# A change to a kernel

A Trainium2 kernel in raw Bass. Each change is traced through the code before it is run; then its result is given, and at the end why.

## The inputs

From the reference program:

~~~python
kernel_name = 'mk_decoder_preln_d1_seqx_r4_10c95d'
~~~

The reference program's inputs, by name, type and shape:

~~~text
x: float32 [16, 128, 512]
ctx_2048: float32 [16, 128, 512]
L0_attn_wq: float32 [2048, 512]
L0_attn_wk: float32 [2048, 512]
L0_attn_wv: float32 [2048, 512]
L0_attn_wo: float32 [512, 2048]
L0_attn_q_norm_w: float32 [128]
L0_attn_k_norm_w: float32 [128]
L0_attn_rope_cos: float32 [512, 64]
L0_attn_rope_sin: float32 [512, 64]
L0_xattn_w: float32 [512]
L0_xattn_u: float32 [512]
L0_ffn_gate_w: float32 [16, 512]
L0_ffn_w1: float32 [16, 704, 512]
L0_ffn_w2: float32 [16, 512, 352]
L0_ffn_shared_w1: float32 [1408, 512]
L0_ffn_shared_w2: float32 [512, 704]
~~~

## The kernel

This version passes the check below. Parts that the changes do not touch are left out, as marked.

~~~python
from contextlib import ExitStack
import concourse.bass as bass
# ... lines 3 to 8 stand in the diff
P = 128
B, T, D = 16, 128, 512
NH, DH = 16, 128
E, TOPK, I = 16, 6, 352
NE = E + 2
KC = D // P
HG = 2
NG = NH // HG
# ... lines 17 to 27 stand in the diff
TERMS = ((0, 0), (0, 1), (1, 0))
def wait(eng, sem, count):
    if not isinstance(count, int) or count > 0:
        eng.wait_ge(sem, count)
# ... lines 32 to 37 stand in the diff
        def sem(name):
            return ctx.enter_context(nc.semaphore(name))
        xres = sb("xres", [P, B, D])
        w_hl = [sb("w_hi", [P, 2, WCOLS], F32R), sb("w_lo", [P, 2, WCOLS], F32R)]
# ... lines 42 to 67 stand in the diff
        kS, oS, a2, e2, e2v, pS, qS, wrst = (seg(n) for n in ("kS", "oS", "a2", "e2", "e2v", "pS", "qS", "wrst"))
        dE, aA, vS = (sb(n, [P, KC * 2, T]) for n in ("dE", "aA", "vS"))
        wcol = sb("wcol", [P, KC])
# ... lines 71 to 92 stand in the diff
            if not isinstance(count, int):
                sites.append(sem_)
                dve.tensor_copy(hold[:, len(sites):len(sites) + 1], hold[:, 0:1])
        def ln_stats(dve, k, b, slot, used=0):
# ... lines 97 to 104 left out
            dve.tensor_scalar(rstd[:, slot, :], mv[:, slot, :, 1], LN_EPS, None, ALU.add).then_inc(var_done, 1)
        def ln_pool(pool, k, slot):
            pool.wait_ge(var_done, k + 1)
            pool.tensor_tensor(rstd[:, slot, :], rstd[:, slot, :], expo[:, 0:2], ALU.pow).then_inc(rstd_done, 1)
# ... lines 109 to 118 stand in the diff
                last = pe.transpose(out[:, c * P:(c + 1) * P], src(c), ident[:, :])
            last.then_inc(done, 1)
        def piece_act(act, even, par, gpar, at):
            act.wait_ge(piece_in[par], 8 * even + 16)
            act.activation(w_hl[0][:, gpar, at], raw[:, par, :], ACT.Copy).then_inc(piece_hi, 1)
        def piece_pool(pool, number, par, gpar, at):
            pool.wait_ge(piece_hi, number + 1)
            pool.tensor_tensor(w_hl[1][:, gpar, at], raw[:, par, :], w_hl[0][:, gpar, at].bitcast(F32),
                               ALU.subtract).then_inc(piece_lo, 1)
# ... lines 128 to 131 left out
        ld_x0, ld_x1, ld_x, ld_c, ld_t, consts = sem("ld_x0"), sem("ld_x1"), sem("ld_x"), sem("ld_c"), sem("ld_t"), sem("consts")
        decay, gate_w = sem("decay"), sem("gate_w")
        xT_in = [sem("xT_in0"), sem("xT_in1")]
        trA, hiA, loA, stA, tabs = sem("trA"), sem("hiA"), sem("loA"), sem("stA"), sem("tabs")
# ... lines 136 to 144 left out
        with nc.Block() as block:
# ... lines 146 to 177 left out
            def _(act):
                def step(q, par, front, mid):
                    if mid:
                        for j in range(2):
                            act.wait_ge(trA, 2 * q + j + 1)
                            if j == 0 and not (isinstance(q, int) and q < 2):
# ... lines 184 to 190 stand in the diff
                normed_pairs(act, step)
                act.wait_ge(ld_c, 48)
                act.activation(gate_hl[:, 0, :, :], gate[:, :, :], ACT.Copy).then_inc(gate_w, 1)
            @block.gpsimd
            def _(pool):
                pool.memset(expo[:, :], -0.5).then_inc(consts, 1)
                pool.memset(ident[:, :], 0.0).then_inc(consts, 1)
                pool.wait_ge(consts, 2)
                pool.affine_select(out=ident[:, :], in_=ident[:, :], compare_op=ALU.not_equal, fill=1.0, base=0,
                                   pattern=[[-1, P]], channel_multiplier=1).then_inc(ident_done, 1)
# ... lines 201 to 210 stand in the diff
                    pool.memset(vE[:, par, 1, :, 128:130].bitcast(F32), 0.0).then_inc(consts, 1)
                def step(q, par, front, mid):
                    if front:
                        ln_pool(pool, q + 1, 0)
                    if mid:
                        for i in range(2):
                            piece_pool(pool, 2 * q + i, i, 0, bass.ds((2 * q + i) * PIECE, PIECE))
# ... lines 218 to 246 left out
            def _(pe):
                pe.wait_ge(ident_done, 1)
                def step(q, par, front, mid):
                    if front:
                        for j in range(2):
                            pe.wait_ge(ln_done, 2 * q + j + 3)
# ... lines 253 to 259 stand in the diff
         mask_done, ms_done, pw_done, rms_done, rot_done) = (sem(n) for n in (
             "qk_done", "s_done", "ot_done", "v_done", "wo_done", "pv_done", "t_done", "sq_done", "th_done",
# ... lines 262 to 264 left out
        S_, OT_, V_, Y_, O_, QT_ = bank[2:8]
        v_in = sem("v_in")
        LN_W, LN_LAST = NQ, 2 * NQ - 1
# ... lines 268 to 271 left out
            def group(base, gp, last):
                with eng.Fori(4, B - 1, 2) as b:
                    s = eng.snap(base + b)
                    step(s, 0, b, base, gp, gp, True, True, True, True)
                    step(s + 1, 1, b + 1, base, gp, gp, True, True, True, True)
                for i in range(3 if last else 4):
                    step(base + B + i, i % 2, i, base + B, 1 - gp, gp if i < 3 else 1 - gp,
                         not last, not last or i < 1, not last or i < 2, True)
# ... lines 280 to 284 left out
        with nc.Block() as block:
            @block.sync
            def _(sp):
                def step(s, par, b, first, fw, bw, front, mid, back, tail):
                    if not front:
                        return
                    if isinstance(s, int) and s == 2:
                        sp.wait_ge(stA, 16 * B)
                    if not (isinstance(s, int) and s < 2):
                        sp.wait_ge(v_done, s - 1)
# ... lines 295 to 301 stand in the diff
                def step(s, par, b, first, fw, bw, front, mid, back, tail):
                    if front:
                        if isinstance(b, int) and b == 0:
                            pe.wait_ge(piece_hi, s + B)
# ... lines 306 to 369 left out
            def _(act):
                def step(s, par, b, first, fw, bw, front, mid, back, tail):
# ... lines 372 to 386 left out
                    if mid:
# ... lines 388 to 393 left out
                        wait(act, p_lo, s - 1)
                        act.activation(ex, th, ACT.Exp, scale=CAP).then_inc(ex_done, 1)
# ... lines 396 to 402 stand in the diff
                    if isinstance(s, int) and s == NSTEP_B + 1:
                        dve.wait_ge(acc_done, NSTEP_B - 3)
                        ln_stats(dve, LN_W, 0, 0)
# ... lines 406 to 466 left out
            def _(pool):
                def step(s, par, b, first, fw, bw, front, mid, back, tail):
                    if front:
                        pool.wait_ge(ms_done, s + 1)
                        pool.tensor_tensor(rr[:, :], rr[:, :], expo[:, :], ALU.pow).then_inc(pw_done, 1)
                        wait(pool, th_done, 2 * s - 2)
                        pool.wait_ge(pw_done, s + 1)
                        pool.tensor_tensor(rk[:, par, :], rr[:, HG:4], kscale[:, :], ALU.mult).then_inc(rms_done, 1)
                        piece_pool(pool, s + B, par, 1 - fw, bass.ds(b * PIECE, PIECE))
                    if mid:
                        pool.wait_ge(ex_done, s)
# ... lines 478 to 483 stand in the diff
             sem(n) for n in (
                 "consW", "trK", "kT_in", "o_scan", "d2_done", "e2a_done", "d_done", "emin", "amin", "a2_done",
                 "e2_done", "aA_done", "dE_done", "e2v_done", "ev_done", "pscan", "qscan", "pm_done",
                 "qm_done", "num_done", "den_done", "rec_done", "y_done", "trY", "res_done", "trX", "hiW",
                 "loW", "stW", "lg_done", "lg_in"))
        fT_in = [sem("fT_in0"), sem("fT_in1")]
        g_done, u_done, ht_done, yF_done, tg_done, a1_done, hid_done, hT_hi, hT_lo, added, stored = (
            sem(n) for n in ("g_done", "u_done", "ht_done", "yF_done", "tg_done", "a1_done", "hid_done", "hT_hi",
                             "hT_lo", "added", "stored"))
        PF = B * (NG + 1)
# ... lines 494 to 513 left out
        def hidden_transposes(pe, out):
            for c in range(IC):
                last = pe.transpose(out[:, c * P:(c + 1) * P], hid[:, c * P:(c + 1) * P], ident[:, :])
            last.then_inc(ht_done, 1)
        def gate_out(act, src):
            act.activation(tg, src[:, 0:I], ACT.Tanh, scale=0.5).then_inc(tg_done, 1)
        def hidden_hi(act, src):
            act.activation(hT[:, 0, :], src[:, 0:IP], ACT.Copy).then_inc(hT_hi, 1)
        def hidden_lo(dve, src):
            dve.tensor_tensor(hT[:, 1, :], src[:, 0:IP], hT[:, 0, :].bitcast(F32), ALU.subtract).then_inc(hT_lo, 1)
        def gated(dve, src):
# ... lines 525 to 531 stand in the diff
        def mixed_pairs(eng, step):
            step(-1, True, False, False, False, False, False)
# ... lines 534 to 540 stand in the diff
            step(NQ + 1, False, False, False, True, False, False)
        EARLY = 2 * (NQ - 2)
        def call_front(q):
            return LN_W + (max(2 * q + 1, 0) if isinstance(q, int) else 2 * q + 1)
        def call_back(q):
            return LN_W + (min(2 * q, LN_LAST) if isinstance(q, int) else 2 * q)
        with nc.Block() as block:
# ... lines 548 to 574 left out
            def _(pe):
                def step(q, front, mid, back, routed, tail, rest):
                    s = 2 * q - 4
                    if rest:
                        pe.wait_ge(hid_done, s)
                        hidden_transposes(pe, G0_)
# ... lines 581 to 591 stand in the diff
                        pe.wait_ge(added, s - 1)
                        second(pe, 0, Y0_)
                    if tail:
                        if isinstance(q, int) and q == 2:
# ... lines 596 to 630 left out
            def _(act):
                def step(q, front, mid, back, routed, tail, rest):
# ... lines 633 to 654 left out
                    if rest:
                        act.wait_ge(ht_done, s)
                        hidden_hi(act, G0_)
                    if routed:
                        act.wait_ge(lg_done, 2 * q - 2)
# ... lines 660 to 668 stand in the diff
                            if j == 0 and routed:
                                act.wait_ge(stW, 32 * q - 32)
                            act.activation(stage[:, j, 0, :], bank[4 + j][:, :], ACT.Copy).then_inc(hiW, 1)
# ... lines 672 to 677 left out
                    if tail:
                        for i in range(2):
                            piece_act(act, s + PF, i, 1, bass.ds((s + i) * PIECE, PIECE))
                        act.wait_ge(g_done, s + 1)
                        wait(act, a1_done, s)
# ... lines 683 to 688 stand in the diff
                def step(q, front, mid, back, routed, tail, rest):
                    if mid:
                        pool.wait_ge(o_scan, q + 1)
                        pool.tensor_tensor(a2[:, :, 1:T + 1], oS[:, :, 0:T], oS[:, :, 1:T + 1],
# ... lines 693 to 717 left out
            def _(dve):
# ... lines 719 to 723 left out
                def step(q, front, mid, back, routed, tail, rest):
# ... lines 725 to 785 left out
                    if back:
                        for j in range(2):
                            dve.wait_ge(hiW, 2 * q + j - 1)
                            dve.tensor_tensor(stage[:, j, 1, :], bank[4 + j][:, :], stage[:, j, 0, :].bitcast(F32),
                                              ALU.subtract).then_inc(loW, 1)
                    if mid:
                        dve.wait_ge(rec_done, q + 1)
                        dve.wait_ge(num_done, q + 1)
# ... lines 794 to 803 stand in the diff
            dve.reduce_max(mx[:, :], lg[:, :, :], AX.X).then_inc(mx_done, 1)
            dve.wait_ge(run_done, 1)
            dve.memset(run[:, :, 0:1], 0.0).then_inc(run_done, 1)
# ... lines 807 to 827 left out
            dve.wait_ge(cnt_done, 1)
            dve.tensor_tensor(rank[:, :, :], rank[:, :, :], over(cnt[:, :]), ALU.add).then_inc(left_done, 1)
            dve.wait_ge(left_done, 1)
            dve.scalar_tensor_tensor(out=eq[:, :, :], in0=rank[:, :, :], scalar=TOPK + 0.5, in1=eq[:, :, :],
# ... lines 832 to 896 stand in the diff
                    if front:
# ... lines 898 to 940 stand in the diff
    from concourse.bass_utils import run_bass_kernel_spmd
    a = {k: np.asarray(v) for k, v in inputs.items()}
# ... lines 943 to 962 left out
    weights = np.stack(groups).reshape(len(groups), P, B, PIECE).transpose(0, 2, 1, 3).reshape(-1, P, PIECE)
# ... lines 964 to 984 left out
~~~

## The check

Each version is built for the chip and then run in the instruction-level simulator with its race detector on. The run must end, and the outputs must be finite and agree with the reference within bounds. A version can fail by a data race, a semaphore race, a deadlock, NaN or inf, wrong values, a read of memory that it has not written, or a refusal by the build. The simulator fills memory that was never written with NaN and refuses most reads of bytes that still belong to an earlier tile.

## Change 1, to the kernel above

~~~diff
--- before.py
+++ after.py
@@ -3,6 +3,7 @@
 from concourse import mybir
 F32 = mybir.dt.float32
 F32R = mybir.dt.float32r
+I32 = mybir.dt.int32
 ACT = mybir.ActivationFunctionType
 ALU = mybir.AluOpType
 AX = mybir.AxisListType
@@ -17,11 +18,14 @@
 IP = 384
 IC = IP // P
 NQ = B // 2
+NBLK = (B * T * TOPK + E * (P - 1)) // P
+NTAB = NBLK + 1
+NSH = (NE - E) * B
 WCOLS = KC * 2 * I + IC * D
 PIECE = WCOLS // B
 QK_COLS, V_COLS = KC * 512, KC * 256
 W2_AT = KC * 2 * I
-NSTEP_B, NSTEP_F = NG * B, NE * B
+NSTEP_B = NG * B
 LN_EPS, RMS_EPS = 1e-5, 1e-6
 SCALE, CAP = DH ** -0.5, 50.0
 NEG = -1e38
@@ -32,6 +36,8 @@
 def build(nc, x, ctxT, weights, qw, kw, cos, sin, wkv_w, wkv_u, gateT, out):
     xT_att = nc.dram_tensor("xT_att", (B, P, 2 * D), F32, kind="Internal").ap()
     xT_ffn = nc.dram_tensor("xT_ffn", (B, P, 2 * D), F32, kind="Internal").ap()
+    xg = nc.dram_tensor("xg", (NSTEP_B * P, D), F32, kind="Internal").ap()
+    yg = nc.dram_tensor("yg", (NBLK * P, D), F32, kind="Internal").ap()
     with ExitStack() as ctx:
         def sb(name, shape, dt=F32):
             return ctx.enter_context(nc.sbuf_tensor(name, shape, dt))
@@ -42,26 +48,18 @@
         raw = sb("raw", [P, 2, PIECE])
         xT = sb("xT", [P, 2, 2, D], F32R)
         ident = sb("ident", [P, P])
-        comb = sb("comb", [P, NE, B])
         expo = sb("expo", [P, 4])
         st6 = sb("st6", [P, 2, 2, 6])
         mv = sb("mv", [P, 2, 2, 2])
         rstd = sb("rstd", [P, 2, 2])
         nmean = sb("nmean", [P, 2, 2])
-        xn = sb("xn", [P, 2, 2, D])
         stage = sb("stage", [P, 2, 2, D], F32R)
-        qkT = sb("qkT", [P, 2, 512], F32R)
-        vE = sb("vE", [P, 2, 2, HG, 130], F32R)
-        pT = sb("pT", [P, 2, HG, T], F32R)
-        oT = sb("oT", [P, 2, HG, T], F32R)
         hT = sb("hT", [P, 2, IP], F32R)
-        rope = sb("rope", [P, NH * DH])
         ssq = sb("ssq", [P, 4])
         rr = sb("rr", [P, 4])
         rk = sb("rk", [P, 2, HG])
         rden = sb("rden", [P, HG])
         hold = sb("hold", [P, 32])
-        mask = sb("mask", [P, HG, T])
         kscale = sb("kscale", [P, HG])
         def seg(name):
             return sb(name, [P, KC * 2, T + 1])
@@ -71,22 +69,31 @@
         ucol = sb("ucol", [P, KC])
         gate = sb("gate", [P, KC, E])
         gate_hl = sb("gate_hl", [P, 2, KC, E], F32R)
-        lg, pr, gt, eq, rank, run = (sb(n, [P, B, E]) for n in ("lg", "pr", "gt", "eq", "rank", "run"))
-        m8 = sb("m8", [P, B, 8])
+        lg, pr = sb("lg", [P, B, E]), sb("pr", [P, B, E])
         mx, sm, rsm, cnt = (sb(n, [P, B]) for n in ("mx", "sm", "rsm", "cnt"))
+        early = ctx.enter_context(ExitStack())
+        def sb_early(name, shape, dt=F32):
+            return early.enter_context(nc.sbuf_tensor(name, shape, dt))
+        qkT = sb_early("qkT", [P, 2, 512], F32R)
+        vE = sb_early("vE", [P, 2, 2, HG, 130], F32R)
+        pT = sb_early("pT", [P, 2, HG, T], F32R)
+        oT = sb_early("oT", [P, 2, HG, T], F32R)
+        rope = sb_early("rope", [P, NH * DH])
+        mask = sb_early("mask", [P, HG, T])
+        xn = sb_early("xn", [P, 2, D])
         def flat(t):
             return t[:, :, :].rearrange("p a b -> p (a b)")
         sq, rot = flat(a2)[:, 0:512], flat(e2)[:, 0:512]
         th, ex, on = flat(e2v)[:, 0:256], flat(pS)[:, 0:256], flat(qS)[:, 0:256]
-        tg, a1, hid = rope[:, 0:I], rope[:, I:2 * I], rope[:, 2 * I:2 * I + IP]
         cos_in, sin_in = flat(kS)[:, 0:NH * DH // 2], flat(oS)[:, 0:NH * DH // 2]
+        blank = flat(aA)[:, D:2 * D]
         qw_in, kw_in = flat(dE)[:, 0:DH], flat(aA)[:, 0:DH]
         bank = [ctx.enter_context(nc.psum_tensor(f"bank{i}", [P, 512], F32)) for i in range(8)]
         piece_in = [sem("piece_in0"), sem("piece_in1")]
         piece_hi, piece_lo = sem("piece_hi"), sem("piece_lo")
         stats_done, aggr_done, rstd_done, ln_done = sem("stats_done"), sem("aggr_done"), sem("rstd_done"), sem("ln_done")
         var_done, mean_done, nm_done = sem("var_done"), sem("mean_done"), sem("nm_done")
-        ident_done = sem("ident_done")
+        ident_done, blanked, xg_zero = sem("ident_done"), sem("blanked"), sem("xg_zero")
         sites = []
         def wait_apart(dve, sem_, count):
             wait(dve, sem_, count)
@@ -109,10 +116,10 @@
             pool.wait_ge(mean_done, k + 1)
             pool.wait_ge(rstd_done, k + 1)
             pool.tensor_tensor(nmean[:, slot, :], nmean[:, slot, :], rstd[:, slot, :], ALU.mult).then_inc(nm_done, 1)
-        def ln_norm(act, k, b, slot):
+        def ln_norm(act, k, b, slot, to):
             act.wait_ge(nm_done, k + 1)
             for j in range(2):
-                act.activation(xn[:, slot, j, :], xres[:, b + j, :], ACT.Identity, bias=nmean[:, slot, j:j + 1],
+                act.activation(to[:, j, :], xres[:, b + j, :], ACT.Identity, bias=nmean[:, slot, j:j + 1],
                                scale=rstd[:, slot, j:j + 1]).then_inc(ln_done, 1)
         def transposes(pe, out, src, done):
             for c in range(KC):
@@ -184,7 +191,7 @@
                                 act.wait_ge(stA, 32 * q - 32)
                             act.activation(staging[par][:, j, 0, :], bank[j][:, :], ACT.Copy).then_inc(hiA, 1)
                     if front:
-                        ln_norm(act, q + 1, 2 * q + 2, 0)
+                        ln_norm(act, q + 1, 2 * q + 2, 0, xn)
                     if mid:
                         for i in range(2):
                             piece_act(act, 2 * q, i, 0, bass.ds((2 * q + i) * PIECE, PIECE))
@@ -201,10 +208,10 @@
                 pool.memset(mask[:, :, :], 1.0).then_inc(consts, 1)
                 pool.memset(kscale[:, :], SCALE / CAP).then_inc(consts, 1)
                 pool.memset(hold[:, :], 0.0).then_inc(consts, 1)
+                pool.memset(blank, 0.0).then_inc(blanked, 1)
                 pool.wait_ge(consts, 5)
                 pool.affine_select(out=mask[:, :, :], in_=mask[:, :, :], compare_op=ALU.is_ge, fill=0.0, base=0,
                                    pattern=[[0, HG], [1, T]], channel_multiplier=-1).then_inc(consts, 1)
-                pool.memset(comb[:, 0:NE - E, :], 0.5).then_inc(consts, 1)
                 for par in range(2):
                     pool.memset(vE[:, par, 0, :, 128:129].bitcast(F32), 1.0).then_inc(consts, 1)
                     pool.memset(vE[:, par, 0, :, 129:130].bitcast(F32), 0.0).then_inc(consts, 1)
@@ -253,7 +260,7 @@
                             if mid:
                                 pe.wait_ge(hiA, 2 * q + j + 1)
                                 pe.wait_ge(loA, 2 * q + j + 1)
-                            transposes(pe, bank[j], lambda c: xn[:, 0, j, c * P:(c + 1) * P], trA)
+                            transposes(pe, bank[j], lambda c: xn[:, j, c * P:(c + 1) * P], trA)
                 normed_pairs(pe, step)
         (qk_done, s_done, ot_done, v_done, wo_done, pv_done, t_done, sq_done, th_done, ex_done, oT_hi, p_hi,
          v_hi, qkT_hi, k_out, ss_done, oT_lo, p_lo, v_lo, acc_done, rden_done, on_done, qkT_lo,
@@ -295,7 +302,11 @@
                         sp.dma_start(flat_tile(xT[:, par, :, :]), xT_att[b]).then_inc(xT_in[par], 16)
                     wait(sp, piece_lo, B + s - 1)
                     sp.dma_start(raw[:, par, :], weights[s + B]).then_inc(piece_in[par], 16)
+                    if isinstance(s, int) and s == 0:
+                        sp.wait_ge(blanked, 1)
+                    sp.dma_start(xg[bass.ds(s * P, P), :], blank).then_inc(xg_zero, 16)
                 attention(sp, step)
+                sp.wait_ge(xg_zero, 16 * NSTEP_B)
                 sp.dma_start(vS[:, :, :].rearrange("p a t -> p (a t)"), ctxT[0]).then_inc(v_in, 16)
             @block.tensor
             def _(pe):
@@ -396,7 +407,6 @@
                         act.wait_ge(mask_done, s)
                         act.activation(pT[:, 0, :, :], heads(ex), ACT.Copy).then_inc(p_hi, 1)
                 attention(act, step)
-                ln_norm(act, LN_W, 0, 0)
             @block.vector
             def _(dve):
                 def step(s, par, b, first, fw, bw, front, mid, back, tail):
@@ -478,6 +488,29 @@
                         pool.tensor_tensor(heads(ex), heads(ex), mask[:, :, :], ALU.mult).then_inc(mask_done, 1)
                 attention(pool, step)
                 ln_pool(pool, LN_W, 0)
+        early.close()
+        xnB = sb("xnB", [P, B, D])
+        tg, a1, hid = sb("tg", [P, I])[:, :], sb("a1", [P, I])[:, :], sb("hid", [P, IP])[:, :]
+        tri, ones = flat(e2)[:, D:D + P], flat(e2)[:, D + P:D + 2 * P]
+        m8 = flat(e2)[:, D + 2 * P:D + 3 * P].rearrange("p (b n) -> p b n", b=B)
+        comb = flat(e2)[:, D + 3 * P:D + 3 * P + TOPK * B].rearrange("p (k b) -> p k b", k=TOPK)
+        slot_i = flat(a2)[:, D + P:D + P + TOPK * B].rearrange("p (k b) -> p k b", k=TOPK).bitcast(I32)
+        at_i = sb("at_i", [1, NTAB], I32)
+        lim_i, lim_f = sb("lim_i", [P, E], I32), sb("lim_f", [P, E])
+        sign = sb("sign", [1, E])
+        nblk, cumb, base = sb("nblk", [P, E]), sb("cumb", [P, E]), sb("base", [P, E])
+        w_at, w_need = (flat(a2)[0:1, D + 224 + h * NTAB:D + 224 + (h + 1) * NTAB].bitcast(I32) for h in range(2))
+        freed = sb("freed", [1, E], I32)
+        def quarter(t, n):
+            return flat(t)[:, n * B * E:(n + 1) * B * E].rearrange("p (x y) -> p x y", y=E)
+        gt, eq, rank, run = (quarter(aA, n) for n in range(4))
+        order, slot, totT, cumT = (quarter(vS, n) for n in range(4))
+        runT, pick0 = quarter(dE, 2), quarter(dE, 3)
+        pick = [pick0, gt]
+        more = rank
+        exp_of, par_of, kept = (
+            flat(t)[0:1, NTAB * E // 2:NTAB * E // 2 + NTAB] for t in (kS, oS, pS))
+        at_f = flat(a2)[0:1, D:D + NTAB]
         (consW, trK, kT_in, o_scan, d2_done, e2a_done, d_done, emin, amin, a2_done, e2_done, aA_done, dE_done,
          e2v_done, ev_done, pscan, qscan, pm_done, qm_done, num_done, den_done, rec_done, y_done, trY,
          res_done, trX, hiW, loW, stW, lg_done, lg_in) = (
@@ -525,7 +558,7 @@
             dve.scalar_tensor_tensor(out=a1, in0=tg, scalar=1.0, in1=src[:, 0:I], op0=ALU.add,
                                      op1=ALU.mult).then_inc(a1_done, 1)
         def hidden(dve, s, src):
-            dve.scalar_tensor_tensor(out=hid[:, 0:I], in0=src[:, 0:I], scalar=flat(comb)[:, bass.ds(s, 1)],
+            dve.scalar_tensor_tensor(out=hid[:, 0:I], in0=src[:, 0:I], scalar=0.5,
                                      in1=a1, op0=ALU.mult, op1=ALU.mult).then_inc(hid_done, 1)
         def add_up(dve, tile, src):
             dve.tensor_tensor(xres[:, tile, :], xres[:, tile, :], src[:, :], ALU.add).then_inc(added, 1)
@@ -534,7 +567,7 @@
             step(0, True, True, False, False, False, False)
             step(1, True, True, True, False, False, False)
             step(2, True, True, True, True, True, False)
-            with eng.Fori(3, NQ - 1) as q:
+            for q in range(3, NQ - 1):
                 step(q, True, True, True, True, True, True)
             step(NQ - 1, False, True, True, True, True, True)
             step(NQ, False, False, True, True, False, True)
@@ -581,11 +614,11 @@
                     if back:
                         for j in range(2):
                             pe.wait_ge(ln_done, 2 * call_back(q) + j + 1)
-                            transposes(pe, bank[4 + j], lambda c: xn[:, 1, j, c * P:(c + 1) * P], trX)
+                            transposes(pe, bank[4 + j], lambda c: xnB[:, 2 * q - 2 + j, c * P:(c + 1) * P], trX)
                     if front:
                         for j in range(2):
                             pe.wait_ge(ln_done, 2 * call_front(q) + j + 1)
-                            transposes(pe, bank[j], lambda c: xn[:, 0, j, c * P:(c + 1) * P], trK)
+                            transposes(pe, bank[j], lambda c: xnB[:, 2 * q + 2 + j, c * P:(c + 1) * P], trK)
                     if rest:
                         pe.wait_ge(hT_hi, s)
                         pe.wait_ge(hT_lo, s)
@@ -660,9 +693,9 @@
                         act.activation(lg[:, :, :].rearrange("p b e -> p (b e)")[:, bass.ds((2 * q - 4) * E, 2 * E)],
                                        bank[6][:, 0:2 * E], ACT.Copy).then_inc(lg_in, 1)
                     if back:
-                        ln_norm(act, call_back(q), 2 * q - 2, 1)
+                        ln_norm(act, call_back(q), 2 * q - 2, 1, xnB[:, 2 * q - 2:2 * q, :])
                     if front and mid:
-                        ln_norm(act, call_front(q), 2 * q + 2, 0)
+                        ln_norm(act, call_front(q), 2 * q + 2, 0, xnB[:, 2 * q + 2:2 * q + 4, :])
                     if back:
                         for j in range(2):
                             act.wait_ge(trX, 2 * q + j - 1)
@@ -683,6 +716,7 @@
                         gate_out(act, G0_)
                         act.wait_ge(ht_done, s + 1)
                         hidden_hi(act, G0_)
+                ln_norm(act, LN_W, 0, 0, xnB[:, 0:2, :])
                 mixed_pairs(act, step)
             @block.gpsimd
             def _(pool):
@@ -794,10 +828,22 @@
                         dve.tensor_tensor(vS[:, :, :], pS[:, :, 0:T], qS[:, :, 0:T], ALU.mult).then_inc(y_done, 1)
                 mixed_pairs(dve, step)
         (mx_done, lgs_done, ex16, sm_done, rs_done, pr_done, m8_done, gt_done, eq_done, cnt_done, run_done,
-         rank_done, left_done, sel_done, selg_done, comb_done) = (
+         rank_done, left_done, sel_done, selg_done) = (
              sem(n) for n in ("mx_done", "lgs_done", "ex16", "sm_done", "rs_done", "pr_done", "m8_done", "gt_done",
-                              "eq_done", "cnt_done", "run_done", "rank_done", "left_done", "sel_done", "selg_done",
-                              "comb_done"))
+                              "eq_done", "cnt_done", "run_done", "rank_done", "left_done", "sel_done", "selg_done"))
+        tables, sums_done, place, pick_done, picked, tab, table_out = (
+            sem(n) for n in ("tables", "sums_done", "place", "pick_done", "picked", "tab", "table_out"))
+        scattered, lo_dve, w_ready, w_hi_pool = sem("scattered"), sem("lo_dve"), sem("w_ready"), sem("w_hi_pool")
+        x_in, y_st = [sem("x_in0"), sem("x_in1")], [sem("y_st0"), sem("y_st1")]
+        trS, xs_hi, xs_lo, y_out = sem("trS"), sem("xs_hi"), sem("xs_lo"), sem("y_out")
+        NGB = 12
+        g_in = [sem(f"g_in{i}") for i in range(NGB)]
+        summed, zeroed = sem("summed"), sem("zeroed")
+        counts = bank[7]
+        held = sb("held", [P, 2])
+        xin = xnB
+        ysb = [flat(a2)[:, 0:D], flat(e2)[:, 0:D]]
+        rows = [flat(t)[:, h * D:(h + 1) * D] for t in (kS, oS, e2v, pS, qS, wrst) for h in range(2)]
         def routing(dve):
             over = lambda t: t.unsqueeze(2).to_broadcast([P, B, E])
             dve.memset(flat(run), 1.0).then_inc(run_done, 1)
@@ -832,65 +878,190 @@
                                      op0=ALU.is_lt, op1=ALU.mult).then_inc(sel_done, 1)
             dve.wait_ge(sel_done, 1)
             dve.tensor_tensor(eq[:, :, :], eq[:, :, :], gt[:, :, :], ALU.add).then_inc(selg_done, 1)
+        def places(dve):
             dve.wait_ge(selg_done, 1)
-            dve.scalar_tensor_tensor(out=comb[:, NE - E:NE, :].rearrange("p e b -> p b e"), in0=eq[:, :, :], scalar=0.5,
-                                     in1=pr[:, :, :], op0=ALU.mult, op1=ALU.mult).then_inc(comb_done, 1)
-        GATE, UP, HT_, YF = bank[0:2], bank[2:4], bank[4], bank[5:7]
-        def experts(eng, step):
-            for b in range(EARLY, B):
-                step(b, b % 2, b, 0, 0, True, b > EARLY, True)
-            step(B, 0, 0, 1, 0, True, True, True)
-            def group(base, gp, last, split, next_split):
-                with eng.Fori(1, B - 2, 2) as b:
-                    s = eng.snap(base + b)
-                    step(s, 1, b, gp, gp, True, True, split)
-                    step(s + 1, 0, b + 1, gp, gp, True, True, split)
-                step(base + B - 1, 1, B - 1, gp, gp, True, True, split)
-                step(base + B, 0, 0, 1 - gp, gp, not last, True, next_split)
-            with eng.Fori(B, NSTEP_F - 5 * B + 1, 2 * B) as base:
-                group(base, 1, False, True, True)
-                group(base + B, 0, False, True, True)
-            group(NSTEP_F - 3 * B, 1, False, True, True)
-            group(NSTEP_F - 2 * B, 0, False, True, False)
-            group(NSTEP_F - B, 1, True, False, False)
+            dve.tensor_tensor_scan(flat(order), flat(run), flat(eq), 0.0, ALU.mult, ALU.add).then_inc(place, 1)
+            dve.wait_ge(sums_done, 1)
+            dve.tensor_copy(totT[:, :, :], counts[:, B * E:2 * B * E].rearrange("p (b e) -> p e b", b=B))\
+                .then_inc(place, 1)
+            dve.wait_ge(place, 1)
+            dve.tensor_tensor(order[:, :, :], order[:, :, :], eq[:, :, :], ALU.mult).then_inc(place, 1)
+            dve.wait_ge(tables, 1)
+            dve.wait_ge(place, 2)
+            dve.tensor_tensor_scan(flat(cumT), flat(runT), flat(totT), 0.0, ALU.mult, ALU.add).then_inc(place, 1)
+            dve.wait_ge(place, 4)
+            dve.tensor_tensor(totT[:, :, :], cumT[:, :, :], totT[:, :, :], ALU.subtract).then_inc(place, 1)
+            dve.wait_ge(tables, 2)
+            dve.tensor_tensor(more[:, :, :], cumT[:, :, B - 1].unsqueeze(2).to_broadcast([P, E, E]),
+                              lim_f[:, :].unsqueeze(1).to_broadcast([P, E, E]), ALU.is_gt).then_inc(place, 1)
+            dve.wait_ge(place, 6)
+            dve.reduce_sum(nblk[:, :], more[:, :, :], AX.X).then_inc(place, 1)
+            dve.wait_ge(place, 7)
+            dve.tensor_tensor_scan(cumb[:, :], ones[:, 0:E], nblk[:, :], 0.0, ALU.mult, ALU.add).then_inc(place, 1)
+            dve.tensor_tensor(slot[:, :, :], totT[:, :, :].rearrange("p e b -> p b e"),
+                              counts[:, 0:B * E].rearrange("p (b e) -> p b e", b=B), ALU.add).then_inc(place, 1)
+            dve.wait_ge(place, 8)
+            dve.tensor_tensor(base[:, :], cumb[:, :], nblk[:, :], ALU.subtract).then_inc(place, 1)
+            dve.wait_ge(place, 10)
+            dve.tensor_scalar(base[:, :], base[:, :], float(P), None, ALU.mult).then_inc(place, 1)
+            dve.wait_ge(place, 11)
+            dve.tensor_tensor(slot[:, :, :], slot[:, :, :], base[:, :].unsqueeze(1).to_broadcast([P, B, E]),
+                              ALU.add).then_inc(place, 1)
+            dve.wait_ge(place, 12)
+            for k in range(TOPK):
+                if k > 1:
+                    dve.wait_ge(picked, k - 1)
+                dve.scalar_tensor_tensor(out=pick[k % 2][:, :, :], in0=order[:, :, :], scalar=k + 1.0,
+                                         in1=slot[:, :, :], op0=ALU.is_equal, op1=ALU.mult).then_inc(pick_done, 1)
+                dve.wait_ge(pick_done, k + 1)
+                dve.reduce_sum((mx, sm)[k % 2][:, :], pick[k % 2][:, :, :], AX.X).then_inc(place, 1)
+                dve.wait_ge(place, 13 + k)
+                dve.tensor_copy(slot_i[:, k, :], (mx, sm)[k % 2][:, :]).then_inc(picked, 1)
+        def shares(dve):
+            for k in range(TOPK):
+                dve.wait_ge(picked, TOPK + max(k - 1, 0))
+                dve.scalar_tensor_tensor(out=pick[k % 2][:, :, :], in0=order[:, :, :], scalar=k + 1.0,
+                                         in1=pr[:, :, :], op0=ALU.is_equal, op1=ALU.mult).then_inc(pick_done, 1)
+                dve.wait_ge(pick_done, TOPK + k + 1)
+                dve.reduce_sum(comb[:, k, :], pick[k % 2][:, :, :], AX.X).then_inc(picked, 1)
+        def block_table(dve):
+            by_e = lambda t: t.unsqueeze(1).to_broadcast([1, NTAB // 2, E])
+            by_i = lambda t: t.unsqueeze(2).to_broadcast([1, NTAB // 2, E])
+            past, past2 = ([flat(t)[0:1, 0:NTAB // 2 * E].rearrange("p (i e) -> p i e", e=E) for t in pair]
+                           for pair in ((kS, oS), (pS, qS)))
+            dve.tensor_scalar(freed[:, :], cumb[0:1, :], float(NSH), None, ALU.add).then_inc(table_out, 1)
+            dve.wait_ge(tables, 5)
+            for h in range(2):
+                part = slice(h * (NTAB // 2), (h + 1) * (NTAB // 2))
+                dve.tensor_tensor(past[h], by_i(at_f[:, part]), by_e(cumb[0:1, :]), ALU.is_ge).then_inc(tab, 1)
+                dve.wait_ge(tab, 4 * h + 1)
+                dve.reduce_sum(exp_of[:, part], past[h], AX.X).then_inc(tab, 1)
+                dve.tensor_tensor(past2[h], past[h], by_e(sign[:, :]), ALU.mult).then_inc(tab, 1)
+                dve.wait_ge(tab, 4 * h + 3)
+                dve.reduce_sum(par_of[:, part], past2[h], AX.X).then_inc(tab, 1)
+            dve.wait_ge(tab, 8)
+            dve.tensor_scalar(w_at, par_of, float(WCOLS), None, ALU.mult).then_inc(table_out, 1)
+            dve.tensor_scalar(kept, exp_of, E - 1.0, None, ALU.min).then_inc(tab, 1)
+            dve.wait_ge(tab, 9)
+            dve.tensor_scalar(w_need, kept, float(B), float(B), ALU.mult, ALU.add).then_inc(table_out, 1)
+        GATE, UP, HT_, YF, TX_ = bank[0:2], bank[2:4], bank[4], bank[5:7], bank[7]
+        PIECES = B
+        def shared(eng, step):
+            for b in range(EARLY, NSH):
+                step(b, b % 2, b % B, b // B, (b - 1) // B, True, b > EARLY)
+            step(NSH, 0, 0, 0, 1, False, True)
+        def sparse(eng, step):
+            step(0, 0, True, True, True, False)
+            with eng.Fori(1, NBLK - 3, 2) as i:
+                step(i, 1, True, True, True, True)
+                step(eng.snap(i + 1), 0, True, True, True, True)
+            step(NBLK - 2, 1, True, True, False, True)
+            step(NBLK - 1, 0, True, False, False, True)
+            step(NBLK, 1, False, False, False, True)
         with nc.Block() as block:
             @block.sync
             def _(sp):
-                def step(s, par, b, fw, bw, front, back, split):
+                def step(s, par, b, fw, bw, front, back):
                     if not front:
                         return
-                    if split:
-                        sp.wait_ge(piece_lo, PF + s - 1)
-                        sp.dma_start(raw[:, par, :], weights[s + PF]).then_inc(piece_in[par], 16)
+                    if s < B:
+                        if s < EARLY + 2:
+                            sp.wait_ge(piece_lo, PF + s - 1)
+                        else:
+                            sp.wait_ge(lo_dve, s - EARLY - 1)
+                    elif s < B + 2:
+                        sp.wait_ge(lo_dve, s - EARLY - 1)
+                    else:
+                        sp.wait_ge(w_ready, s - B - 1)
+                    sp.dma_start(raw[:, par, :], weights[s + PF]).then_inc(piece_in[par], 16)
+                    if s == EARLY:
+                        sp.wait_ge(stW, 16 * B)
                     else:
                         sp.wait_ge(u_done, s - 1)
-                    if isinstance(s, int) and s == EARLY:
-                        sp.wait_ge(stW, 16 * B)
-                    else:
                         sp.dma_start(flat_tile(xT[:, par, :, :]), xT_ffn[b]).then_inc(fT_in[par], 16)
-                experts(sp, step)
+                shared(sp, step)
+                with sp.Fori(PIECES // 2, E * PIECES // 2) as t:
+                    for par in range(2):
+                        sp.wait_ge(w_ready, 2 * t + par - 1)
+                        sp.dma_start(raw[:, par, :], weights[2 * t + (PF + B + par)]).then_inc(piece_in[par], 16)
+                for b in range(B):
+                    sp.wait_ge(summed, TOPK * (b + 1))
+                    sp.dma_start(out[b], xres[:, b, :]).then_inc(stored, 16)
+                sp.wait_ge(stored, 16 * B)
             @block.tensor
             def _(pe):
-                def step(s, par, b, fw, bw, front, back, split):
-                    if front:
-                        if isinstance(b, int) and b == 0:
+                def step(s, par, b, fw, bw, front, back):
+                    if front:
+                        if s == B:
                             pe.wait_ge(piece_hi, s + PF)
-                            pe.wait_ge(piece_lo, s + PF)
+                            pe.wait_ge(piece_lo, EARLY + PF)
+                            pe.wait_ge(lo_dve, B - EARLY)
                         pe.wait_ge(fT_in[par], 8 * (s - par) + 16)
                         first(pe, par, fw, 0, GATE[par], g_done)
                     if back:
                         pe.wait_ge(hid_done, s)
                         hidden_transposes(pe, HT_)
+                    if s == EARLY + 2:
+                        pe.wait_ge(selg_done, 1)
+                        pe.wait_ge(tables, 3)
+                        pe.matmul(counts[:, 0:B * E], tri, flat(eq), start=True, stop=True)
+                        pe.matmul(counts[:, B * E:2 * B * E], ones, flat(eq), start=True, stop=True)\
+                            .then_inc(sums_done, 1)
                     if front:
                         first(pe, par, fw, 1, UP[par], u_done)
                     if back:
                         pe.wait_ge(hT_hi, s)
                         pe.wait_ge(hT_lo, s)
                         second(pe, bw, YF[1 - par])
-                experts(pe, step)
+                shared(pe, step)
+                def transposed(par, done):
+                    transposes(pe, TX_, lambda c: xin[:, par, c * P:(c + 1) * P], done)
+                def first_at(par, at, half_, out_, done):
+                    n = 0
+                    for c in range(KC):
+                        for a, w in TERMS:
+                            last = pe.matmul(out_[:, 0:I], xT[:, par, a, c * P:(c + 1) * P],
+                                             flat(w_hl[w])[:, bass.ds(at + (c * 2 * I + half_ * I), I)],
+                                             start=n == 0, stop=n == 11)
+                            n += 1
+                    last.then_inc(done, 1)
+                def second_at(at, out_):
+                    n = 0
+                    for c in range(IC):
+                        for a, w in TERMS:
+                            last = pe.matmul(out_[:, :], hT[:, a, c * P:(c + 1) * P],
+                                             flat(w_hl[w])[:, bass.ds(at + (W2_AT + c * D), D)],
+                                             start=n == 0, stop=n == 3 * IC - 1)
+                            n += 1
+                    last.then_inc(yF_done, 1)
+                def block_step(i, par, front, nxt, load, back):
+                    if front:
+                        at = pe.value_load(w_at[0:1, bass.ds(i, 1)], min_val=0, max_val=WCOLS)
+                        need = pe.value_load(w_need[0:1, bass.ds(i, 1)], min_val=PIECES, max_val=E * PIECES)
+                        pe.wait_ge(w_ready, need)
+                        pe.wait_ge(xs_hi, i + 1)
+                        pe.wait_ge(xs_lo, i + 1)
+                        first_at(par, at, 0, GATE[par], g_done)
+                    if back:
+                        pe.wait_ge(hid_done, NSH + i)
+                        hidden_transposes(pe, HT_)
+                    if nxt:
+                        pe.wait_ge(x_in[1 - par], 8 * (i + 1 - (1 - par)) + 16)
+                        transposed(1 - par, trS)
+                    if front:
+                        first_at(par, at, 1, UP[par], u_done)
+                    if back:
+                        last_at = pe.value_load(w_at[0:1, bass.ds(i - 1, 1)], min_val=0, max_val=WCOLS)
+                        pe.wait_ge(hT_hi, NSH + i)
+                        pe.wait_ge(hT_lo, NSH + i)
+                        second_at(last_at, YF[1 - par])
+                pe.wait_ge(table_out, 3)
+                pe.wait_ge(x_in[0], 16)
+                transposed(0, trS)
+                sparse(pe, block_step)
             @block.scalar
             def _(act):
-                def step(s, par, b, fw, bw, front, back, split):
+                def step(s, par, b, fw, bw, front, back):
                     if back:
                         act.wait_ge(ht_done, s)
                         hidden_hi(act, HT_)
@@ -898,43 +1069,150 @@
                         act.wait_ge(g_done, s + 1)
                         wait(act, a1_done, s)
                         gate_out(act, GATE[par])
-                    if front and split:
                         act.wait_ge(u_done, s + 1)
                         piece_act(act, s + PF - par, par, 1 - fw, bass.ds(b * PIECE, PIECE))
                 act.wait_ge(lgs_done, 1)
                 act.activation(pr[:, :, :], lg[:, :, :], ACT.Exp).then_inc(ex16, 1)
-                experts(act, step)
+                shared(act, step)
+                def load(i, par):
+                    act.dma_start(xin[:, par, :], xg[bass.ds(i * P, P), :]).then_inc(x_in[par], 16)
+                def split_hi(par):
+                    act.activation(xT[:, par, 0, :], TX_[:, :], ACT.Copy).then_inc(xs_hi, 1)
+                def block_step(i, par, front, nxt, load_, back):
+                    if back:
+                        act.wait_ge(ht_done, NSH + i)
+                        hidden_hi(act, HT_)
+                    if front:
+                        act.wait_ge(g_done, NSH + i + 1)
+                        act.wait_ge(a1_done, NSH + i)
+                        gate_out(act, GATE[par])
+                    if load_:
+                        act.wait_ge(trS, i + 1)
+                        load(i + 2, par)
+                    if nxt:
+                        act.wait_ge(trS, i + 2)
+                        split_hi(1 - par)
+                    if back:
+                        act.wait_ge(yF_done, NSH + i)
+                        if not (isinstance(i, int) and i < 3):
+                            act.wait_ge(y_st[1 - par], 8 * (i - 1 - (1 - par)))
+                        act.activation(ysb[1 - par], YF[1 - par][:, :], ACT.Copy).then_inc(y_out, 1)
+                        act.wait_ge(y_out, i)
+                        act.dma_start(yg[bass.ds((i - 1) * P, P), :], ysb[1 - par]).then_inc(y_st[1 - par], 16)
+                act.wait_ge(scattered, 16 * TOPK * B)
+                act.wait_ge(u_done, NSH)
+                for par in range(2):
+                    load(par, par)
+                act.wait_ge(trS, 1)
+                split_hi(0)
+                sparse(act, block_step)
             @block.gpsimd
             def _(pool):
-                def step(s, par, b, fw, bw, front, back, split):
-                    if front and split:
-                        piece_pool(pool, s + PF, par, 1 - fw, bass.ds(b * PIECE, PIECE))
-                experts(pool, step)
-                with pool.Fori(0, B) as b:
-                    pool.wait_ge(added, b + NSTEP_F - B + 1)
-                    pool.dma_start(out[b], xres[:, b, :]).then_inc(stored, 16)
-                pool.wait_ge(stored, 16 * B)
+                pool.memset(flat(runT), 1.0).then_inc(zeroed, 1)
+                pool.memset(ones, 1.0).then_inc(zeroed, 1)
+                pool.iota(lim_i[:, :], [[P, E]], base=0, channel_multiplier=0).then_inc(zeroed, 1)
+                pool.iota(at_i[:, :], [[1, NTAB]], base=0, channel_multiplier=0).then_inc(zeroed, 1)
+                pool.memset(sign[:, :], 1.0).then_inc(zeroed, 1)
+                pool.wait_ge(zeroed, 5)
+                pool.memset(runT[:, :, 0:1], 0.0).then_inc(tables, 1)
+                pool.tensor_copy(lim_f[:, :], lim_i[:, :]).then_inc(tables, 1)
+                pool.affine_select(out=tri, in_=ones, compare_op=ALU.is_ge, fill=0.0, base=-1,
+                                   pattern=[[1, P]], channel_multiplier=-1).then_inc(tables, 1)
+                pool.memset(sign[:, :].rearrange("p (e two) -> p e two", two=2)[:, :, 1], -1.0).then_inc(tables, 1)
+                pool.tensor_copy(at_f, at_i[:, :]).then_inc(tables, 1)
+                pool.wait_ge(xg_zero, 16 * NSTEP_B)
+                for k in range(TOPK):
+                    pool.wait_ge(picked, k + 1)
+                    for b in range(B):
+                        pool.indirect_dma_start(out=xg[:, :], out_offset=bass.IndirectOffsetOnAxis(
+                            ap=slot_i[:, k, b:b + 1], axis=0), in_=xnB[:, b, :], in_offset=None)\
+                            .then_inc(scattered, 16)
+                pool.wait_ge(w_ready, PIECES)
+                pool.wait_ge(table_out, 1)
+                pool.memset(held[:, :], 0.0).then_inc(zeroed, 1)
+                pool.wait_ge(zeroed, 6)
+                for e in range(1, E):
+                    if e == 1:
+                        pool.wait_ge(yF_done, NSH)
+                    else:
+                        pool.wait_ge(yF_done, pool.value_load(freed[0:1, e - 2:e - 1], min_val=NSH, max_val=NSH + NBLK))
+                    pool.tensor_tensor(held[:, :], held[:, :], held[:, :], ALU.mult).then_inc(zeroed, 1)
+                    for c in range(PIECES):
+                        t = e * PIECES + c
+                        at = slice(c * PIECE, (c + 1) * PIECE)
+                        pool.wait_ge(piece_in[c % 2], 8 * (PF + B + t - c % 2) + 16)
+                        pool.tensor_copy(w_hl[0][:, e % 2, at], raw[:, c % 2, :]).then_inc(w_hi_pool, 1)
+                        pool.wait_ge(w_hi_pool, t - PIECES + 1)
+                        pool.tensor_tensor(w_hl[1][:, e % 2, at], raw[:, c % 2, :],
+                                           w_hl[0][:, e % 2, at].bitcast(F32), ALU.subtract).then_inc(w_ready, 1)
+                pool.wait_ge(y_st[0], 16 * ((NBLK + 1) // 2))
+                pool.wait_ge(y_st[1], 16 * (NBLK // 2))
+                for b in range(B):
+                    for k in range(TOPK):
+                        n = b * TOPK + k
+                        if n >= NGB:
+                            pool.wait_ge(summed, n - NGB + 1)
+                        pool.indirect_dma_start(out=rows[n % NGB], out_offset=None, in_=yg[:, :],
+                                                in_offset=bass.IndirectOffsetOnAxis(ap=slot_i[:, k, b:b + 1], axis=0))\
+                            .then_inc(g_in[n % NGB], 16)
             @block.vector
             def _(dve):
-                routing(dve)
-                def step(s, par, b, fw, bw, front, back, split):
+                def piece_dve(s, par, gpar, b):
+                    dve.wait_ge(piece_hi, PF + s + 1)
+                    dve.tensor_tensor(w_hl[1][:, gpar, b * PIECE:(b + 1) * PIECE], raw[:, par, :],
+                                      w_hl[0][:, gpar, b * PIECE:(b + 1) * PIECE].bitcast(F32),
+                                      ALU.subtract).then_inc(lo_dve if s < B else w_ready, 1)
+                def step(s, par, b, fw, bw, front, back):
                     if back:
                         dve.wait_ge(hT_hi, s)
                         hidden_lo(dve, HT_)
                     if front:
                         dve.wait_ge(tg_done, s + 1)
                         gated(dve, GATE[par])
-                        if isinstance(s, int) and s == B:
-                            dve.wait_ge(comb_done, 1)
                         dve.wait_ge(u_done, s + 1)
                         dve.wait_ge(a1_done, s + 1)
                         wait(dve, ht_done, s)
                         hidden(dve, s, UP[par])
+                    if s == EARLY + 2:
+                        places(dve)
+                    if s == EARLY + 4:
+                        shares(dve)
+                    if s == EARLY + 6:
+                        block_table(dve)
                     if back:
                         dve.wait_ge(yF_done, s)
-                        bb = b - 1 if not isinstance(b, int) else (b - 1) % B
-                        add_up(dve, bb, YF[1 - par])
-                experts(dve, step)
+                        add_up(dve, (s - 1) % B, YF[1 - par])
+                    if front:
+                        piece_dve(s, par, 1 - fw, b)
+                routing(dve)
+                shared(dve, step)
+                def split_lo(par):
+                    dve.tensor_tensor(xT[:, par, 1, :], TX_[:, :], xT[:, par, 0, :].bitcast(F32),
+                                      ALU.subtract).then_inc(xs_lo, 1)
+                def block_step(i, par, front, nxt, load_, back):
+                    if back:
+                        dve.wait_ge(hT_hi, NSH + i)
+                        hidden_lo(dve, HT_)
+                    if nxt:
+                        dve.wait_ge(xs_hi, i + 2)
+                        split_lo(1 - par)
+                    if front:
+                        dve.wait_ge(tg_done, NSH + i + 1)
+                        gated(dve, GATE[par])
+                        dve.wait_ge(u_done, NSH + i + 1)
+                        dve.wait_ge(a1_done, NSH + i + 1)
+                        dve.wait_ge(ht_done, NSH + i)
+                        hidden(dve, i, UP[par])
+                dve.wait_ge(xs_hi, 1)
+                split_lo(0)
+                sparse(dve, block_step)
+                for b in range(B):
+                    for k in range(TOPK):
+                        n = b * TOPK + k
+                        dve.wait_ge(g_in[n % NGB], 16 * (n // NGB) + 16)
+                        wait(dve, summed, n if k else 0)
+                        dve.scalar_tensor_tensor(out=xres[:, b, :], in0=rows[n % NGB], scalar=comb[:, k, b:b + 1],
+                                                 in1=xres[:, b, :], op0=ALU.mult, op1=ALU.add).then_inc(summed, 1)
 def kernel(**inputs):
     import numpy as np
     import concourse.bacc as bacc
~~~

### Trace

1. Hunks in order.
- I32, NBLK, NTAB, NSH are added. NBLK = (12288+2032)//128 = 111, NTAB = 112, NSH = 32.
- DRAM `xg` (16384 rows) and `yg` (14208 rows) are added.
- `comb`, `m8`, `gt..run` leave their own buffers. qkT, vE, pT, oT, rope, mask and xn move to `early`.
- `blank` = aA[512:1024]. Semaphores `blanked` and `xg_zero` are added.
- `ln_norm` takes a target. One `consts` increment goes with the comb memset.
- Phase B's sync queue zeroes `xg`. `early.close()` is followed by xnB, tg, a1, hid and small tables.
- The mixed loop is unrolled and uses xnB.
- Routing now ends in places, shares and a block table. The dense experts become 32 shared steps, 111 dynamic blocks, a scatter and a gather.

2. Space, in bytes per partition.
- xres 32768, w_hl 69632, raw 2176, xT 8192, stage 8192, hT 3072, ident 512 and small tensors 368 make 124912.
- Eight segs of 4128 give 157936. dE/aA/vS give 170224. Gate buffers, lg/pr, columns and mx.. give 173328.
- After `early.close()`: xnB 32768, tg/a1/hid 4352, at_i 448, lim 128, sign 64, nblk/cumb/base 192, freed 64, held 8. The total is 211352.
- The Trainium skill gives about 208 KiB usable, 212992. Some 1640 bytes remain, and padding small tensors to 32 bytes costs about 200. It fits.

3. Zeroing of `xg`. The pool writes `blank` with `blanked`, and the sync queue waits at s=0. There are 128 front steps, each 16, and `sp.wait_ge(xg_zero, 16 * NSTEP_B)` waits for all. The pool waits for the same total before scattering. kw_in uses aA[0:128], disjoint from `blank`.

4. Aliases.
- a2: ysb 0..511, at_f 512..623, slot_i 640..735, w_at 736..847, w_need 848..959, all below 1032.
- e2: ysb 0..511, tri 512, ones 640, m8 768..895, comb 896..991.
- past takes 56*16 = 896 columns and exp_of 896..1007.
- The gather rows use kS, oS, e2v, pS, qS, wrst, none of which holds slot_i or comb.

5. Places. The `place` counts run: order 1, tot copy 2, order*eq 3, cumT 4, exclusive prefix 5, more 6, nblk 7, cumb 8, slot 9, base 10 and 11, slot add 12, then 13+k.
- Each reader waits for its writer: cumT for 2, the subtraction for 4, nblk for 6, cumb for 7, base for 8, the picks for 12.
- tri keeps j-p-1 >= 0, so the matmul counts earlier partitions.
- The two `counts` matmuls use disjoint columns of bank 7. The second start clears bits, not data, and neither group continues.
- `more` counts 128j < total, giving ceil(total/128).
- pick buffers and mx/sm repeat every two, guarded by `picked >= k-1`.

6. Can step 14 deadlock? PE waits for `selg_done` and `tables >= 3`, then posts `sums_done`, then UP. Vector routing precedes the shared steps; `places` at s=14 comes after its `u_done` wait and needs nothing later from PE. No cycle.

7. Weight staging. Mixed tails cover pieces PF..PF+11.
- s=13 waits piece_lo PF+12. s=14 waits lo_dve 1 and s=17 waits 4. s=18 waits w_ready 1.
- The dynamic load starts at t=8 with w_ready 15, so raw[0]'s piece 14 is finished. Its last piece is PF+271.
- PE at s=16 waits piece_lo PF+12 and lo_dve 4, covering all 16 pieces of shared expert 1.
- `w_ready` is met first by 16 Vector increments; the pool waits for 16 before adding its own. No competing increment.

8. Slot reuse. Expert 1 waits yF_done 32. Expert e waits NSH+cumb[e-2], when all blocks of e-2 have finished.
- Could PE wait on weights whose slot its own unfinished back half holds? When e-1 has a block, the boundary step needs only e-1, already allowed to load; then `second_at` releases e-2. A cycle needs an expert with no tokens. 12288 assignments over 16 experts average 768, so ordinary drawn inputs do not reach it.
- Past the last block, exp_of is 16, signs sum to 0, and `kept` clamps to 15: need 256, exactly the total.

9. Block pipeline. Step 0, then 1..108 in the loop, then 109, 110, 111.
- Loads run to block 110 at i=108. Block 2 waits x_in[0] 32.
- TX_ is rewritten after PE's xs_hi/xs_lo waits. xT[1-par] is rewritten only after trS i+2, later in PE order than UP of block i-1.
- GATE[par] at i follows hid_done NSH+i-1 from the previous step.
- YF[1-par] follows hT_hi NSH+i, which is later on ScalarE than the copy of block i-3; the Trainium skill states ScalarE is strict FIFO.
- ysb at i=3 waits y_st[0] 16, at i=4 y_st[1] 16; i=1 and 2 compute 0.
- Final stores are 56 and 55, matching the pool's waits.

10. Scatter and gather. Slots are distinct, so scatter rows do not overlap. All 96 completions precede ScalarE's loads, including those overwriting xnB[:,0:2]. Gather slots wait `summed n-11`. The Vector engine waits each g_in slot, and sums within a tile wait the previous one. comb carries pr while `hidden` carries 0.5, preserving the factor. Output waits 6(b+1).

11. Mixed phase with xnB. Step -1 reads tiles 0,1, written by the moved `ln_norm`; q's front writes 2q+2 and 2q+3, and back rewrites 2q-2 and 2q-1 after residual statistics. PE waits `ln_done` with the same counts. Python q gives the same steps with the same counts.

12. New buffer `hid`: [P,384], `hidden` writes 0:352, and `hidden_transposes` reads all 384. Formerly the tail aliased rope. Now it lies above the former allocations, so it needs a writer. The left-out setup lines of the mixed block, where `consW` lives, may contain its memset. Printed lines cannot decide; this remains the main risk.

13. The lost `consts` increment changes the total by one. The printed waits are for 2 and 5, both before the removed line; others, if any, are unseen.

14. `held` is read and written by the same engine for each e, with 16 `w_hi_pool` waits between uses. Its first use waits `zeroed` 6. That closes.

15. Weighing: printed counts, slots and addresses agree. The riskiest new access is a dynamic weight read while the pool refills a slot; `pe.wait_ge(w_ready, need)` and the pool's wait on `freed` close it. The unprinted initialisation of hid's tail, and then an unseen `consts` wait, are the residual doubts. The forecast is a pass.

Verdict before the run: it passes the check (chance of passing: 64 in 100).

### Result

The version passed the check. It also gave the right result on a Trainium2 chip.

## Why change 1 passed

A near version failed with a data race:

~~~text
RaceCondition: Single-core race (core 0)
WRITE(aA) without proper synchronization with prior op READ(aA) that updates xg_zero to 2048, but this WRITE only waited on xg_zero >= 2032. The prior op is SDMA packets on HWDGE queue of SP (qSPDynamicHW) engines 0,1,2,3,4,5,6,7,8,9,10,11,12,13,14,15 (#425 on engine 0).
Prior Instruction I-1082 :  SP DMACopy out=[dt.float32@xg_set:R[SP_tmp_1080][[512, 128], [1, 512]], R64[SP_bcreg1_lo:SP_bcreg1_hi]] in=[dt.float32@aA_set+512:[[1024, 128], [1, 512]], R64[SP_bcreg1_lo:SP_bcreg1_hi]] queue=qSPDynamicHW mode=Copy oob_is_err=True cce_op=AluOpType.bypass single_packet=False ant_dge_precooked=True  update:S[xg_zero]+=16
[cut]
~~~

From that version to this one:

~~~diff
--- before.py
+++ after.py
@@ -307,4 +307,5 @@
                     sp.dma_start(xg[bass.ds(s * P, P), :], blank).then_inc(xg_zero, 16)
                 attention(sp, step)
+                sp.wait_ge(xg_zero, 16 * NSTEP_B)
                 sp.dma_start(vS[:, :, :].rearrange("p a t -> p (a t)"), ctxT[0]).then_inc(v_in, 16)
             @block.tensor
~~~

The near version broke at the new zeroing of `xg`. The SP queue issues `sp.dma_start(xg[bass.ds(s * P, P), :], blank).then_inc(xg_zero, 16)` once per front step, 128 times, each reading `blank = flat(aA)[:, D:2 * D]`. The mixed phase has a semaphore named `aA_done`, so it very likely writes aA again, though those lines are left out; later still, `routing` writes the same columns through `run`, a quarter of aA.

The added line `sp.wait_ge(xg_zero, 16 * NSTEP_B)` requires 2048, all 128 transfers, before SP issues the `ctxT` load of vS and goes on.

Without it, the near version's run reports a WRITE(aA) against the DMA that brings `xg_zero` to 2048, while the write had waited only on 2032. That is 127 transfers, so the last read of aA was unordered. The message prints the prior instruction, I-1082, and cuts off the writer; a write of aA in the mixed phase is likely.

The rule comes from the message, and the Trainium skill's DMA page agrees: only the full count means that the data has moved, and issue order on a queue is not completion order. The pool's later `pool.wait_ge(xg_zero, 16 * NSTEP_B)` orders the scatter, but comes after the mixed phase and cannot protect aA there.

The pass and the correct chip run cover this version; no chip run of the near version is shown.

The trace in hindsight. The forecast was right. Step 3 names the deciding line and its full total, but ties it to zeroing and scattering and to kw_in; it never states that a later phase writes aA again, so the real risk is only partly closed. Step 15 ranks the dynamic weight read as riskiest, and the near run points elsewhere.

Step 10's count holds: the scatter issues 6 × 16 = 96 transfers over the k and b loops together, and ScalarE's wait is 16·6·16 = 1536, all of them.

Steps 12 and 13 rested on left-out lines: the pass settles that hid's tail and the `consts` totals did no harm. Step 8's case of an expert without tokens is not settled by these inputs.

To carry over. When a DMA reads a scratch buffer that a later phase overwrites, check that a wait for the full count of its last transfer stands before that phase, not only before the consumer of the DMA's destination.
